# First raw-Bass version of a two-layer pre-norm GNN kernel: one shared schedule of adjacency blocks, split-float matmuls and a pipelined input normalisation

A Trainium2 kernel in raw Bass, reviewed for correctness before it was run.

## The reference

~~~python
import numpy as np
import jax
import jax.numpy as jnp
def _softmax(x, axis=-1):
    return jax.nn.softmax(x, axis=axis)
def _gelu(x):
    return jax.nn.gelu(x, approximate=True)
def _silu(x):
    return jax.nn.silu(x)
def _sigmoid(x):
    return jax.nn.sigmoid(x)
def _layernorm(x, axis=-1, eps=1e-05):
    m = jnp.mean(x, axis=axis, keepdims=True)
    v = jnp.var(x, axis=axis, keepdims=True)
    return (x - m) / jnp.sqrt(v + eps)
def _scatter_add(tgt, idx, src, axis=0):
    return tgt.at[idx].add(src)
def _segment_sum(src, seg, n):
    return jax.ops.segment_sum(src, seg, n)
kernel_name = 'mk_adj_preln_d2_adj_r2_2010b6'
def setup_inputs(seed: int=0):
    np.random.seed(seed)
    _w = jnp.asarray
    def _rec_inputs():
        import jax
        import jax.numpy as jnp
        _gk = jax.random.key(seed)
        x = -0.000929 + 1 * jax.random.normal(jax.random.fold_in(_gk, 1), (8192, 64), jnp.float32)
        _a = jax.random.bernoulli(jax.random.fold_in(_gk, 2), 0.000244141, (8192, 8192))
        _a = jnp.logical_or(_a, jnp.swapaxes(_a, -1, -2))
        _a = jnp.logical_or(_a, jnp.eye(8192, dtype=bool))
        _af = _a.astype(jnp.float32)
        _af = _af * jax.random.uniform(jax.random.fold_in(_gk, 3), (8192, 8192), jnp.float32, 0.05, 1)
        adj = _af
        return (x, adj)
    x, adj = _rec_inputs()
    def _L0_gnn_setup():
        import jax, jax.numpy as jnp
        import numpy as np
        P_DROP = 0.1
        key = jax.random.key(seed)
        k1, k2, k3 = jax.random.split(key, 3)
        N, D = (8192, 64)
        x = jax.random.normal(k1, (N, D), dtype=jnp.float32)
        adj = jax.random.uniform(k2, (N, N), dtype=jnp.float32)
        u = jax.random.uniform(k3, (N, D), dtype=jnp.float32)
        return {'x': x, 'adj': adj, 'u': u}
    _L0_gnn_all = _L0_gnn_setup()
    _L0_gnn_in = {k: v for k, v in _L0_gnn_all.items() if k in ('u',)}
    del _L0_gnn_all
    def _L1_gnn_setup():
        import jax, jax.numpy as jnp
        import numpy as np
        N = 8192
        F_IN = 64
        F_OUT = 64
        key = jax.random.key(seed)
        k1, k2, k3 = jax.random.split(key, 3)
        inp = jax.random.normal(k1, (N, F_IN), dtype=jnp.float32)
        adj = jax.random.uniform(k2, (N, N), dtype=jnp.float32)
        limit = np.sqrt(6.0 / (F_IN + F_OUT)).astype(np.float32)
        W = jax.random.uniform(k3, (F_IN, F_OUT), dtype=jnp.float32, minval=-limit, maxval=limit)
        b = jnp.zeros((F_OUT,), dtype=jnp.float32)
        return {'input': inp, 'adj': adj, 'W': W, 'b': b}
    _L1_gnn_all = _L1_gnn_setup()
    _L1_gnn_in = {k: v for k, v in _L1_gnn_all.items() if k in ('W', 'b')}
    del _L1_gnn_all
    return {'x': x, 'adj': adj, 'L0_gnn_u': _L0_gnn_in['u'], 'L1_gnn_W': _L1_gnn_in['W'], 'L1_gnn_b': _L1_gnn_in['b']}
def reference(x, adj, L0_gnn_u, L1_gnn_W, L1_gnn_b):
    import jax
    import jax.numpy as jnp
    def _L0_gnn_ref(x, adj, u):
        import jax, jax.numpy as jnp
        import numpy as np
        P_DROP = 0.1
        keep = (u >= P_DROP).astype(x.dtype)
        x_drop = x * keep / (1.0 - P_DROP)
        return jnp.matmul(adj, x_drop)
    def _L1_gnn_ref(input, adj, W, b):
        import jax, jax.numpy as jnp
        import numpy as np
        N = 8192
        F_IN = 64
        F_OUT = 64
        h = input @ W
        out = adj @ h + b
        return out
    h = jnp.maximum(_layernorm(x, axis=-1), 0.0)
    x = x + _L0_gnn_ref(h, adj, L0_gnn_u)
    h = jnp.maximum(_layernorm(x, axis=-1), 0.0)
    x = x + _L1_gnn_ref(h, adj, L1_gnn_W, L1_gnn_b)
    return x
_drawn_inputs = setup_inputs
def setup_inputs(seed=0):
    import zlib
    import numpy as np
    out = dict(_drawn_inputs(seed))
    spreads = {'L1_gnn_b': (0.0, 0.1)}
    factors = {}
    for name, (base, spread) in spreads.items():
        noise = np.random.default_rng([zlib.crc32(name.encode()), seed]).standard_normal(out[name].shape)
        drawn = base * np.exp(spread * noise) if base else spread * noise
        out[name] = jnp.asarray(drawn.astype(out[name].dtype))
    for name, factor in factors.items():
        out[name] = (out[name] * factor).astype(out[name].dtype)
    return out
~~~

## The kernel

A first version; none has passed the check yet.

The kernel computes both GNN layers over an 8192 by 8192 adjacency. It streams 512 by 512 blocks so that each lower block serves both layers in one load, and it keeps near-diagonal blocks in SBUF for reuse. Blocks that serve one layer are split into float32r high and low parts, and blocks that serve both go through an fp32 matmul. Sums are kept transposed in six PSUM banks, copied out, then folded and turned back by small matmuls that also apply W. Normalisation and dropout of x run in five groups of growing size, interleaved with the first units so that the matmuls can start early.

~~~python
import concourse.bass as bass
from concourse import mybir
from contextlib import ExitStack
P = 128
N = 8192
D = 64
BLK = 512
BLOCKS = N // BLK
TILES = BLK // P
BAND = 2
SLOTS = 10
CHUNK_TILES = 2
CHUNKS = TILES // CHUNK_TILES
SPLIT_BUFS = 3
COPY_BUFS = 3
H2_BUFS = 3
SUM_BANKS = 6
ROW_BANKS = 2
LEAD = 5
GROUPS = [(0, 1), (1, 2), (2, 4), (4, 8), (8, 16)]
SCRATCH_SLOTS = 4
DROP = 0.1
EPS = 1e-05
class Unit:
    def __init__(self, kind, i, k):
        self.kind = kind
        self.i, self.k = i, k
class Sum:
    def __init__(self, kind, i):
        self.kind, self.i = kind, i
def order_of_units():
    units, row_end = [], {}
    seen = set()
    left_over = []
    for s in range(BLOCKS + 1):
        row = []
        if s < BLOCKS:
            diagonal = [Unit("one", s, k) for k in range(s, min(s + BAND + 1, BLOCKS))]
            right = [Unit("one", s, k) for k in range(s + BAND + 1, BLOCKS)]
            left = [Unit("both", s, k) for k in range(s)]
            row = diagonal + right if s == 0 else right + left[:-1] + diagonal + left[-1:]
        batches = []
        if s > 0:
            for i in range(s - BAND - 1):
                if s == BLOCKS or i % 2 == s % 2:
                    ks = [k for k in range(i + BAND + 1, s) if (i, k) not in seen]
                    seen.update((i, k) for k in ks)
                    batches.append([Unit("two", i, k) for k in ks])
            kept = [[Unit("two", i, s - 1)] for i in range(max(0, s - 1 - BAND), s)]
            batches = kept[:1] + batches[:len(batches) // 2] + kept[1:2] + batches[len(batches) // 2:] + kept[2:]
            if s == BLOCKS:
                batches.sort(key=lambda b: len(b) < 2)
        batches = [b for b in batches if b]
        lead = min(LEAD, len(row))
        spread = batches[:-1] if len(batches) > 4 and s < BLOCKS else batches
        if s == BLOCKS:
            for b in left_over + batches:
                units += b
            break
        units += [u for b in left_over for u in b]
        left_over = batches[len(spread):]
        gaps = len(row) - lead
        done = 0
        for n, u in enumerate(row):
            units.append(u)
            if n >= lead:
                due = len(spread) * (n - lead + 1) // gaps
                while done < due:
                    units += spread[done]
                    done += 1
        row_end[s] = len(units) - 1
        while units[row_end[s]].i != s or units[row_end[s]].kind == "two":
            row_end[s] -= 1
    return units, row_end
def plan():
    units, row_end = order_of_units()
    where = {}
    loads, sums = [], []
    last_use = {}
    for n, u in enumerate(units):
        u.n = n
        last_use[(u.i, u.k), u.kind == "two" and u.k > u.i + BAND] = n
    for n, u in enumerate(units):
        again = u.kind == "two" and u.k > u.i + BAND
        kept = u.kind == "two" and not again
        if kept:
            u.load = where[u.i, u.k]
        else:
            keep = u.kind == "one" and u.k <= u.i + BAND
            load = {"i": u.i, "k": u.k, "last": last_use[(u.i, u.k), False] if keep else n, "index": len(loads)}
            loads.append(load)
            where[u.i, u.k] = u.load = load
    free = [-1] * (SLOTS - SCRATCH_SLOTS) + [BLOCKS] * SCRATCH_SLOTS
    holder = [None] * SLOTS
    uses = [0] * SLOTS
    for load in loads:
        slot = min(range(SLOTS), key=lambda q: free[q])
        load["slot"], load["before"] = slot, holder[slot]
        uses[slot] += 1
        load["arrived"] = 16 * uses[slot]
        load["scratch"] = slot >= SLOTS - SCRATCH_SLOTS and holder[slot] is None
        holder[slot], free[slot] = load, load["last"]
    chunks = both = 0
    for u in units:
        u.first_chunk = chunks
        if u.kind == "both":
            both += 1
        else:
            chunks += CHUNKS
        u.chunks, u.boths = chunks, both
    open_sums = {}
    for u in units:
        if u.kind == "two":
            key = ("band", u.i) if u.k <= u.i + BAND else ("batch", u.i)
        else:
            key = (u.kind, u.i)
        if key[0] == "batch" and key in open_sums and units[open_sums[key].last + 1] is not u:
            del open_sums[key]
        if key not in open_sums:
            open_sums[key] = Sum(*key)
            open_sums[key].first = u.n
            sums.append(open_sums[key])
        u.sum = open_sums[key]
        u.sum.last = u.n
    results = []
    for s in sums:
        if s.kind in ("one", "both"):
            s.at = row_end[s.i]
        else:
            s.at = s.last
    for s, at in row_end.items():
        results.append({"at": at, "row": s, "sums": [q for q in sums if q.kind in ("one", "both") and q.i == s]})
    results += [{"at": q.at, "row": None, "i": q.i, "sums": [q]} for q in sums if q.kind not in ("one", "both")]
    results.sort(key=lambda r: r["at"])
    copies = 0
    for n, r in enumerate(results):
        r["index"] = n
        for q in sorted(r["sums"], key=lambda q: q.last):
            q.copy = copies
            q.result = n
            copies += 1
    bank_free = [(-1, None)] * SUM_BANKS
    for q in sorted(sums, key=lambda q: q.first):
        bank = min(range(SUM_BANKS), key=lambda b: bank_free[b][0])
        q.bank, q.before = bank, bank_free[bank][1]
        assert bank_free[bank][0] < q.first, "more open sums than banks"
        bank_free[bank] = (q.at, q)
    return units, loads, results
def bass_gnn(nc, x, adj, u, w, b, out):
    f32, f32r = mybir.dt.float32, mybir.dt.float32r
    ALU, ACT, AX = mybir.AluOpType, mybir.ActivationFunctionType, mybir.AxisListType
    units, loads, results = plan()
    last_result_of = {}
    for r in results:
        last_result_of[r["row"] if r["row"] is not None else r["i"]] = r["index"]
    copied = {q.copy: q for r in results for q in r["sums"]}
    last_h2_use = {t.k: t for t in units if t.kind == "two"}
    with ExitStack() as ctx:
        def sb(name, shape, dt=f32):
            return ctx.enter_context(nc.sbuf_tensor(name, shape, dt))
        def sem(name):
            return ctx.enter_context(nc.semaphore(name))
        blocks = sb("blocks", [P, SLOTS, TILES * BLK])
        adj_hi = sb("adj_hi", [P, SPLIT_BUFS, CHUNK_TILES * BLK], f32r)
        adj_lo = sb("adj_lo", [P, SPLIT_BUFS, CHUNK_TILES * BLK], f32r)
        xd_split = sb("xd_split", [P, N // P, 2 * D], f32r)
        pair = sb("pair", [P, N // P, 2 * D])
        h2_split = sb("h2_split", [P, H2_BUFS, TILES, 2 * D], f32r)
        rows = sb("rows", [P, N // P, D])
        sums_sb = sb("sums_sb", [P, COPY_BUFS, BLK])
        fold = sb("fold", [P, D])
        fold_w = sb("fold_w", [P, D])
        pair_w = sb("pair_w", [P, 2 * D])
        bias = sb("bias", [P, D])
        eps = sb("eps", [P, 1])
        total = sb("total", [P, N // P])
        square = sb("square", [P, N // P])
        dev = sb("dev", [P, N // P])
        total2 = sb("total2", [P, TILES])
        square2 = sb("square2", [P, TILES])
        dev2 = sb("dev2", [P, TILES])
        centred2 = sb("centred2", [P, TILES, D])
        squares2 = sb("squares2", [P, TILES, D])
        scratch = blocks[:, SLOTS - SCRATCH_SLOTS:SLOTS, :].rearrange("p s n -> p (s n)")
        u_sb = scratch[:, 0:N // P * D].rearrange("p (t d) -> p t d", d=D)
        centred = scratch[:, N // P * D:2 * N // P * D].rearrange("p (t d) -> p t d", d=D)
        banks = ctx.enter_context(nc.psum_tensor("banks", [P, SUM_BANKS, BLK], f32))
        row_banks = ctx.enter_context(nc.psum_tensor("row_banks", [P, ROW_BANKS, BLK], f32))
        block_arrived = [sem(f"block_arrived{n}") for n in range(SLOTS)]
        x_arrived = [sem(f"x_arrived{n}") for n in range(len(GROUPS))]
        u_arrived = [sem(f"u_arrived{n}") for n in range(len(GROUPS))]
        weights_arrived = sem("weights_arrived")
        cleared = sem("cleared")
        constants = sem("constants")
        x_step = sem("x_step")
        x_centred = sem("x_centred")
        x_squared = sem("x_squared")
        x_summed = sem("x_summed")
        x_dev = sem("x_dev")
        keep_ready = sem("keep_ready")
        keep_scaled = sem("keep_scaled")
        xd_ready = sem("xd_ready")
        xd_hi_ready = sem("xd_hi_ready")
        xd_split_ready = sem("xd_split_ready")
        adj_hi_ready = sem("adj_hi_ready")
        adj_lo_ready = sem("adj_lo_ready")
        chunk_used = sem("chunk_used")
        both_used = sem("both_used")
        sum_copied = sem("sum_copied")
        result_ready = sem("result_ready")
        result_used = sem("result_used")
        h2_step = sem("h2_step")
        h2_summed = sem("h2_summed")
        h2_dev = sem("h2_dev")
        h2_ready = sem("h2_ready")
        row_done = sem("row_done")
        stored = sem("stored")
        block = ctx.enter_context(nc.Block())
        def wait_sum_complete(eng, q):
            t = units[q.last]
            if t.kind == "both":
                eng.wait_ge(both_used, t.boths)
            else:
                eng.wait_ge(chunk_used, t.chunks)
        def tiles_of(k):
            return slice(k * TILES, (k + 1) * TILES)
        @block.sync
        def _(sp):
            for load in loads:
                before = load["before"]
                if before is not None:
                    t = units[before["last"]]
                    if t.kind == "both":
                        sp.wait_ge(both_used, t.boths)
                    else:
                        sp.wait_ge(adj_lo_ready, t.chunks)
                elif load["scratch"]:
                    sp.wait_ge(xd_ready, len(GROUPS))
                sp.dma_start(blocks[:, load["slot"], :], adj[load["i"] * BLOCKS + load["k"], :, :])\
                    .then_inc(block_arrived[load["slot"]], 16)
            order = sorted(range(BLOCKS), key=lambda i: last_result_of[i])
            for n, i in enumerate(order):
                sp.wait_ge(row_done, n + 1)
                sp.dma_start(out[:, tiles_of(i), :], rows[:, tiles_of(i), :]).then_inc(stored, 16)
            sp.wait_ge(stored, 16 * BLOCKS)
        @block.gpsimd
        def _(pool):
            nc.gpsimd.memset(eps[:, :], EPS).then_inc(cleared, 1)
            nc.gpsimd.memset(fold[:, :], 0.0).then_inc(cleared, 1)
            nc.gpsimd.memset(pair_w[:, :], 0.0).then_inc(cleared, 1)
            pool.wait_ge(cleared, 3)
            nc.gpsimd.affine_select(out=fold[:, :], in_=fold[:, :], compare_op=ALU.not_equal, fill=1.0,
                                    base=0, pattern=[[-1, D]], channel_multiplier=1).then_inc(cleared, 1)
            nc.gpsimd.affine_select(out=pair_w[:, 0:D], in_=pair_w[:, 0:D], compare_op=ALU.not_equal, fill=1.0,
                                    base=0, pattern=[[-1, D]], channel_multiplier=1).then_inc(cleared, 1)
            pool.wait_ge(cleared, 5)
            nc.gpsimd.affine_select(out=fold[:, :], in_=fold[:, :], compare_op=ALU.not_equal, fill=1.0,
                                    base=-D, pattern=[[-1, D]], channel_multiplier=1).then_inc(constants, 1)
            pool.dma_start(pair_w[D:P, D:2 * D], w).then_inc(weights_arrived, 16)
            pool.dma_start(fold_w[0:D, :], w).then_inc(weights_arrived, 16)
            pool.dma_start(fold_w[D:P, :], w).then_inc(weights_arrived, 16)
            pool.dma_start(bias[:, :], b.rearrange("(a n) -> a n", a=1).to_broadcast([P, D]))\
                .then_inc(weights_arrived, 16)
            for g, (k0, k1) in enumerate(GROUPS):
                t = slice(k0 * TILES, k1 * TILES)
                pool.wait_ge(u_arrived[g], 16)
                nc.gpsimd.tensor_scalar(u_sb[:, t, :], u_sb[:, t, :], DROP, 1.0 / (1.0 - DROP),
                                        ALU.is_ge, ALU.mult).then_inc(keep_ready, 1)
        @block.scalar
        def _(act):
            for g, (k0, k1) in enumerate(GROUPS):
                t = slice(k0 * TILES, k1 * TILES)
                act.dma_start(rows[:, t, :], x[:, t, :]).then_inc(x_arrived[g], 16)
                act.dma_start(u_sb[:, t, :], u[:, t, :]).then_inc(u_arrived[g], 16)
            act.wait_ge(cleared, 1)
            def normalise(g):
                t = slice(GROUPS[g][0] * TILES, GROUPS[g][1] * TILES)
                act.wait_ge(x_centred, g + 1)
                nc.scalar.activation(pair[:, t, D:2 * D], centred[:, t, :], ACT.Square).then_inc(x_squared, 1)
                act.wait_ge(x_summed, g + 1)
                nc.scalar.activation(dev[:, t], square[:, t], ACT.Sqrt, bias=eps[:, 0:1], scale=1.0 / D)\
                    .then_inc(x_dev, 1)
                act.wait_ge(xd_ready, g + 1)
                nc.scalar.activation(xd_split[:, t, 0:D], pair[:, t, 0:D], ACT.Copy).then_inc(xd_hi_ready, 1)
            def split(t):
                act.wait_ge(block_arrived[t.load["slot"]], t.load["arrived"])
                for c in range(CHUNKS):
                    n = t.first_chunk + c
                    if n >= SPLIT_BUFS:
                        act.wait_ge(chunk_used, n - SPLIT_BUFS + 1)
                    nc.scalar.activation(adj_hi[:, n % SPLIT_BUFS, :],
                                         blocks[:, t.load["slot"], c * CHUNK_TILES * BLK:(c + 1) * CHUNK_TILES * BLK],
                                         ACT.Copy).then_inc(adj_hi_ready, 1)
            def copy_out(r):
                for q in sorted(r["sums"], key=lambda q: q.copy):
                    wait_sum_complete(act, q)
                    if q.copy >= COPY_BUFS:
                        act.wait_ge(result_ready, copied[q.copy - COPY_BUFS].result + 1)
                    nc.scalar.activation(sums_sb[:, q.copy % COPY_BUFS, :], banks[:, q.bank, :], ACT.Copy)\
                        .then_inc(sum_copied, 1)
            def deviation(s):
                act.wait_ge(h2_summed, s + 1)
                nc.scalar.activation(dev2[:, :], square2[:, :], ACT.Sqrt, bias=eps[:, 0:1], scale=1.0 / D)\
                    .then_inc(h2_dev, 1)
            for t in units + [None] * 3:
                at = t.n if t else at + 1
                if at in FIRST_UNIT_OF:
                    normalise(FIRST_UNIT_OF[at])
                if t and t.kind != "both":
                    split(t)
                for r in results:
                    if r["at"] + 1 == at:
                        copy_out(r)
                for r in results:
                    if r["at"] + 2 == at and r["row"] is not None:
                        deviation(r["row"])
        @block.vector
        def _(dve):
            steps = [0]
            def link(semaphore, instruction):
                steps[0] += 1
                instruction.then_inc(semaphore, 1)
                dve.wait_ge(semaphore, steps[0])
            def normalise(g):
                k0, k1 = GROUPS[g]
                t = slice(k0 * TILES, k1 * TILES)
                shape = [P, (k1 - k0) * TILES, D]
                dve.wait_ge(x_arrived[g], 16)
                link(x_step, nc.vector.tensor_reduce(total[:, t], rows[:, t, :], AX.X, ALU.add))
                link(x_step, nc.vector.tensor_scalar(total[:, t], total[:, t], -1.0 / D, None, ALU.mult))
                nc.vector.tensor_tensor(centred[:, t, :], rows[:, t, :], total[:, t].unsqueeze(2).to_broadcast(shape),
                                        ALU.add).then_inc(x_centred, 1)
                dve.wait_ge(x_squared, g + 1)
                nc.vector.tensor_reduce(square[:, t], pair[:, t, D:2 * D], AX.X, ALU.add).then_inc(x_summed, 1)
                dve.wait_ge(x_dev, g + 1)
                link(x_step, nc.vector.reciprocal(square[:, t], dev[:, t]))
                dve.wait_ge(keep_ready, g + 1)
                link(x_step, nc.vector.scalar_tensor_tensor(
                    out=centred[:, t, :], in0=centred[:, t, :], scalar=0.0,
                    in1=square[:, t].unsqueeze(2).to_broadcast(shape), op0=ALU.max, op1=ALU.mult))
                nc.vector.tensor_tensor(pair[:, t, 0:D], centred[:, t, :], u_sb[:, t, :], ALU.mult)\
                    .then_inc(xd_ready, 1)
                dve.wait_ge(xd_hi_ready, g + 1)
                nc.vector.tensor_tensor(xd_split[:, t, D:2 * D], pair[:, t, 0:D], xd_split[:, t, 0:D].bitcast(f32),
                                        ALU.subtract).then_inc(xd_split_ready, 1)
            def split(t):
                for c in range(CHUNKS):
                    n = t.first_chunk + c
                    dve.wait_ge(adj_hi_ready, n + 1)
                    nc.vector.tensor_tensor(adj_lo[:, n % SPLIT_BUFS, :],
                                            blocks[:, t.load["slot"], c * CHUNK_TILES * BLK:(c + 1) * CHUNK_TILES * BLK],
                                            adj_hi[:, n % SPLIT_BUFS, :].bitcast(f32), ALU.subtract)\
                        .then_inc(adj_lo_ready, 1)
            h2_steps = [0]
            def link2(instruction):
                h2_steps[0] += 1
                instruction.then_inc(h2_step, 1)
                dve.wait_ge(h2_step, h2_steps[0])
            def row_of_layer_1(r):
                s = r["row"]
                shape = [P, TILES, D]
                mine = rows[:, tiles_of(s), :]
                bank = row_banks[:, r["index"] % ROW_BANKS, :].rearrange("p (t e) -> p t e", e=2 * D)
                dve.wait_ge(result_ready, r["index"] + 1)
                link2(nc.vector.tensor_tensor(mine, mine, bank[:, :, 0:D], ALU.add))
                link2(nc.vector.tensor_reduce(total2[:, :], mine, AX.X, ALU.add))
                link2(nc.vector.tensor_scalar(total2[:, :], total2[:, :], -1.0 / D, None, ALU.mult))
                link2(nc.vector.tensor_tensor(centred2[:, :, :], mine, total2[:, :].unsqueeze(2).to_broadcast(shape),
                                              ALU.add))
                link2(nc.vector.tensor_tensor(squares2[:, :, :], centred2[:, :, :], centred2[:, :, :], ALU.mult))
                nc.vector.tensor_reduce(square2[:, :], squares2[:, :, :], AX.X, ALU.add).then_inc(h2_summed, 1)
                if s > 0:
                    link2(nc.vector.tensor_tensor(mine, mine, bank[:, :, D:2 * D], ALU.add))
                dve.wait_ge(weights_arrived, 64)
                nc.vector.tensor_tensor(mine, mine, bias[:, :].unsqueeze(1).to_broadcast(shape), ALU.add)\
                    .then_inc(result_used, 1)
                dve.wait_ge(h2_dev, s + 1)
                link2(nc.vector.reciprocal(square2[:, :], dev2[:, :]))
                h2 = pair[:, tiles_of(s), D:2 * D]
                split_h2 = h2_split[:, s % H2_BUFS, :, :]
                link2(nc.vector.scalar_tensor_tensor(
                    out=h2, in0=centred2[:, :, :], scalar=0.0,
                    in1=square2[:, :].unsqueeze(2).to_broadcast(shape), op0=ALU.max, op1=ALU.mult))
                if s >= H2_BUFS:
                    dve.wait_ge(chunk_used, last_h2_use[s - H2_BUFS].chunks)
                link2(nc.vector.tensor_copy(split_h2[:, :, 0:D], h2))
                nc.vector.tensor_tensor(split_h2[:, :, D:2 * D], h2, split_h2[:, :, 0:D].bitcast(f32),
                                        ALU.subtract).then_inc(h2_ready, 1)
            def part_of_layer_2(r):
                mine = rows[:, tiles_of(r["i"]), :]
                bank = row_banks[:, r["index"] % ROW_BANKS, 0:TILES * D].rearrange("p (t d) -> p t d", d=D)
                dve.wait_ge(result_ready, r["index"] + 1)
                if r["index"] >= 1:
                    dve.wait_ge(result_used, r["index"])
                done = nc.vector.tensor_tensor(mine, mine, bank, ALU.add)
                done.then_inc(result_used, 1)
                if last_result_of[r["i"]] == r["index"]:
                    dve.wait_ge(result_used, r["index"] + 1)
                    dve.sem_inc(row_done, 1)
            for t in units + [None] * 3:
                at = t.n if t else at + 1
                if at in FIRST_UNIT_OF:
                    normalise(FIRST_UNIT_OF[at])
                if t and t.kind != "both":
                    split(t)
                for r in results:
                    if r["at"] + 2 == at:
                        if r["row"] is not None:
                            row_of_layer_1(r)
                        else:
                            part_of_layer_2(r)
        @block.tensor
        def _(pe):
            def multiply(t):
                q = t.sum
                bank = banks[:, q.bank, :]
                first, last = t.n == q.first, t.n == q.last
                if first and q.before is not None:
                    pe.wait_ge(sum_copied, q.before.copy + 1)
                if t.kind == "one" and t.i == 0:
                    pe.wait_ge(xd_split_ready, GROUP_OF[t.k] + 1)
                if t.kind != "one":
                    pe.wait_ge(h2_ready, t.k + 1)
                if t.kind == "both":
                    pe.wait_ge(block_arrived[t.load["slot"]], t.load["arrived"])
                    for j in range(TILES):
                        done = nc.tensor.matmul(bank, pair[:, t.k * TILES + j, :],
                                                blocks[:, t.load["slot"], j * BLK:(j + 1) * BLK],
                                                start=first and j == 0, stop=last and j == TILES - 1)
                    done.then_inc(both_used, 1)
                    return
                for c in range(CHUNKS):
                    n = t.first_chunk + c
                    pe.wait_ge(adj_lo_ready, n + 1)
                    for jj in range(CHUNK_TILES):
                        j = c * CHUNK_TILES + jj
                        if t.kind == "one":
                            features = xd_split[:, t.k * TILES + j, :]
                        else:
                            features = h2_split[:, t.k % H2_BUFS, j, :]
                        cols = slice(jj * BLK, (jj + 1) * BLK)
                        nc.tensor.matmul(bank, features, adj_hi[:, n % SPLIT_BUFS, cols],
                                         start=first and j == 0, stop=False)
                        done = nc.tensor.matmul(bank, features, adj_lo[:, n % SPLIT_BUFS, cols],
                                                start=False, stop=last and j == TILES - 1)
                    done.then_inc(chunk_used, 1)
            def transpose_out(r):
                if r["index"] == 0:
                    pe.wait_ge(constants, 1)
                    pe.wait_ge(cleared, 5)
                    pe.wait_ge(weights_arrived, 64)
                if r["index"] >= ROW_BANKS:
                    pe.wait_ge(result_used, r["index"] - ROW_BANKS + 1)
                for q in r["sums"]:
                    pe.wait_ge(sum_copied, q.copy + 1)
                bank = row_banks[:, r["index"] % ROW_BANKS, :]
                of = {q.kind: sums_sb[:, q.copy % COPY_BUFS, :] for q in r["sums"]}
                for j in range(TILES):
                    cols = slice(j * P, (j + 1) * P)
                    if r["row"] is None:
                        [only] = of.values()
                        done = nc.tensor.matmul(bank[:, j * D:(j + 1) * D], only[:, cols], fold_w[:, :],
                                                start=True, stop=True)
                    else:
                        at = j * 2 * D
                        if "both" in of:
                            nc.tensor.matmul(bank[:, at:at + 2 * D], of["both"][:, cols], pair_w[:, :],
                                             start=True, stop=False)
                        done = nc.tensor.matmul(bank[:, at:at + D], of["one"][:, cols], fold[:, :],
                                                start="both" not in of, stop=True)
                done.then_inc(result_ready, 1)
            for t in units + [None] * 3:
                at = t.n if t else at + 1
                if t:
                    multiply(t)
                for r in results:
                    if r["at"] + 1 == at:
                        transpose_out(r)
FIRST_UNIT_OF = {max(0, k0 - 1) if k0 != 1 else 1: g for g, (k0, k1) in enumerate(GROUPS)}
GROUP_OF = {k: g for g, (k0, k1) in enumerate(GROUPS) for k in range(k0, k1)}
def kernel(x, adj, L0_gnn_u, L1_gnn_W, L1_gnn_b):
    import numpy as np
    import concourse.bacc as bacc
    from concourse.bass_utils import run_bass_kernel_spmd
    def by_partition(a):
        return np.ascontiguousarray(np.asarray(a).reshape(N // P, P, D).transpose(1, 0, 2))
    blocks = np.ascontiguousarray(
        np.asarray(adj).reshape(BLOCKS, BLK, BLOCKS, TILES, P).transpose(0, 2, 4, 3, 1)
    ).reshape(BLOCKS * BLOCKS, P, TILES * BLK)
    arrays = {"x": by_partition(x), "adj": blocks, "u": by_partition(L0_gnn_u),
              "w": np.ascontiguousarray(L1_gnn_W), "b": np.ascontiguousarray(L1_gnn_b)}
    nc = bacc.Bacc("TRN2", target_bir_lowering=False, num_devices=1)
    args = [nc.dram_tensor(f"in_{name}", a.shape, mybir.dt.from_np(a.dtype), kind="ExternalInput").ap()
            for name, a in arrays.items()]
    out = nc.dram_tensor("out", (P, N // P, D), mybir.dt.float32, kind="ExternalOutput").ap()
    bass_gnn(nc, *args, out)
    r = run_bass_kernel_spmd(nc, [{f"in_{name}": a for name, a in arrays.items()}], core_ids=[0])
    return np.ascontiguousarray(r.results[0]["out"].transpose(1, 0, 2)).reshape(N, D)
~~~

## The check

The check is the build for the chip, then a run in the instruction-level simulator with its race detector on. The run must end, and the outputs must be finite and agree with the reference within bounds. The ways it can end:

A. it passes
B. a data race: two accesses to the same memory (SBUF, PSUM or DRAM) that nothing orders, a PSUM bank conflict among them
C. a semaphore race: a wait that different increments can meet, or an increment or clear that is not ordered with a wait and can change what the wait sees
D. deadlock or hang: instructions wait on each other for ever, whether the build finds the cycle, the simulator stops, or the run times out
E. NaN or inf turns up in an output or on the way
F. wrong values: finite, but they differ from the reference by more than the check allows
G. a read of memory that was never written or still holds another tile's data, or an access out of bounds
H. the build refuses the kernel: no space, an operand or instruction that the hardware rules do not allow, or a check of the builder such as low-precision accumulation
I. the chip stops the program with an error

## The review, before the run

**Input normalisation schedule (least trust).** ACT and DVE both run `if at in FIRST_UNIT_OF: normalise(FIRST_UNIT_OF[at])`, so every group needs a key of its own. The key is `max(0, k0 - 1) if k0 != 1 else 1`, and GROUPS is `[(0, 1), (1, 2), (2, 4), (4, 8), (8, 16)]`.

- k0=0 gives key 0.
- k0=1 gives key 1 by the special case.
- k0=2 gives max(0, 1) = 1.
- k0=4 gives key 3.
- k0=8 gives key 7.

Groups 1 and 2 share key 1 and the later one wins. The dict is `{0: 0, 1: 2, 3: 3, 7: 4}`, so `normalise(1)` is never emitted on either engine.

The semaphores count calls, while the waits use the group number.

- Unit 0 runs `normalise(0)`. `x_centred`, `x_squared`, `x_summed`, `x_dev`, `xd_ready` and `xd_split_ready` all reach 1.
- At unit 1, DVE runs `normalise(2)`. It raises `x_centred` to 2, then stops at `dve.wait_ge(x_squared, g + 1)`, which needs 3 while the value is 1.
- At unit 1, ACT stops at `act.wait_ge(x_centred, g + 1)`, which needs 3 while the value is 2. Nothing else increments either semaphore.
- PE finishes unit 0, then waits for `xd_split_ready >= 2` because `GROUP_OF[1]` is 1. The value stays 1.
- SP issues loads 0 to 5 into slots 0 to 5. Load 6 takes slot 3 and waits for `adj_lo_ready >= 8`. Only two chunks were split.
- Pool finishes, since its loop runs over GROUPS directly.

Four engines are therefore stuck for ever.

**Could something else be reported first?**
- SBUF: blocks 81920, adj_hi and adj_lo 24576, xd_split and pair 65536, h2_split 6144, rows 16384, sums_sb 6144 and about 4.1 KB of small tensors. This is about 204.9 thousand bytes per partition, below the roughly 208 KiB that the Trainium skill's SBUF page gives as usable.
- PSUM: 6 + 2 banks of 2 KiB, exactly eight.
- `assert bank_free[bank][0] < q.first`: open at once are one "one", one "both", at most three bands and one batch. That is at most six, so the assert holds.
- Constants: three memsets, `pool.wait_ge(cleared, 3)`, two selects, then `cleared, 5` before the second select on `fold` and the DMA into `pair_w`. Ordered.
- `weights_arrived`: four DMAs of 16, waited only at 64. Safe.
- x and u loads: one semaphore per group, waited at 16. Safe.
- `u_sb`: Pool rewrites it in place after `u_arrived[g]`, and DVE reads it after `keep_ready`. Safe.
- `normalise(0)`: each same-engine dependence goes through `link` or a round trip through ACT. `centred` is overwritten only after `x_squared`. Safe.
- Unit 0 split: ACT waits for `block_arrived`, DVE for `adj_hi_ready`, PE for `adj_lo_ready`. Chunks 0 and 1 use different buffers. Safe.
- `scratch` overlaps slots 6 to 9. Loads 0 to 5 do not touch it, and the first scratch load waits for `xd_ready, len(GROUPS)`. That count of five could not be reached either.

**Later parts, not reached.**
- Layout: the host transpose gives `[i, k, p, j, r]`, which matches the matmul's contraction over p.
- `fold` is [I; I], `fold_w` is [W; W], and `pair_w` is block diagonal. The algebra is right.
- `start="both" not in of` accumulates onto columns that the "both" matmul has just written, so the written bits are set. Safe.
- `h2_split` reuse waits for `last_h2_use[s - H2_BUFS].chunks`. Batches use k within two rows of its making. Plausible.
- Slots: at most nine kept blocks are live, so a tenth is always free for streaming.

The remaining doubt is a builder rule on some operand or signature, or a race in the few instructions that run before the stall. Neither was found.

A 1%, B 3%, C 1%, D 88%, E 0.5%, F 1%, G 1%, H 4%, I 0.5%.

Forecast: D.

## The result

The version deadlocked.

~~~text
DeadlockException: Deadlock detected!
simulate(): machine quiescent with 12 timeline(s) still parked — deadlock:
  core 0 I-2562: parked on SemWait { wait: SyncWait { sync_type: semaphore, id: 125, ant_name: Some("x_squared"), wait_mode: sem_ge_imm, wait_value: Some(3), wait_reg: None }, receive_overhead_ns: 7 }
  core 0 I-2564: parked on DeviceAcquire { device: Engine { engine: DVE, component: WAIT_STAGE }, role: OTHER, parts: DeviceParts { mask: 65535, mode: 0 } }
  core 0 I-2566: parked on DeviceAcquire { device: Engine { engine: DVE, component: WAIT_STAGE }, role: OTHER, parts: DeviceParts { mask: 65535, mode: 0 } }
  core 0 I-4344: parked on SemWait { wait: SyncWait { sync_type: semaphore, id: 132, ant_name: Some("xd_split_ready"), wait_mode: sem_ge_imm, wait_value: Some(2), wait_reg: None }, receive_overhead_ns: 12 }
  core 0 I-59: parked on SemWait { wait: SyncWait { sync_type: semaphore, id: 134, ant_name: Some("adj_lo_ready"), wait_mode: sem_ge_imm, wait_value: Some(8), wait_reg: None }, receive_overhead_ns: 0 }
  core 0 I-826: parked on SemWait { wait: SyncWait { sync_type: semaphore, id: 124, ant_name: Some("x_centred"), wait_mode: sem_ge_imm, wait_value: Some(3), wait_reg: None }, receive_overhead_ns: 8 }
  core 0 I-828: parked on DeviceAcquire { device: Engine { engine: Activation, component: WAIT_STAGE }, role: OTHER, parts: DeviceParts { mask: 65535, mode: 0 } }
  core 0 I-830: parked on DeviceAcquire { device: Engine { engine: Activation, component: WAIT_STAGE }, role: OTHER, parts: DeviceParts { mask: 65535, mode: 0 } }
  core 0 I-832: parked on DeviceAcquire { device: Engine { engine: Activation, component: WAIT_STAGE }, role: OTHER, parts: DeviceParts { mask: 65535, mode: 0 } }
  core 0 I-834: parked on DeviceAcquire { device: Engine { engine: Activation, component: WAIT_STAGE }, role: OTHER, parts: DeviceParts { mask: 65535, mode: 0 } }
  core 0 I-836: parked on DeviceAcquire { device: Engine { engine: Activation, component: WAIT_STAGE }, role: OTHER, parts: DeviceParts { mask: 65535, mode: 0 } }
  core 0 I-8632: parked on SemWait { wait: SyncWait { sync_type: semaphore, id: 96, ant_name: Some("barrier_Pool_Activation_PE_DVE_SP_gather"), wait_mode: sem_ge_imm, wait_value: Some(4), wait_reg: None }, receive_overhead_ns: 8 }
  Core 0: DVE waits for ACT, ACT waits for DVE.
  Core 0: DVE is stuck at I-2562 (TensorReduce, kernel.py:334): x_squared (Sem125) is 1 and must be >= 3. ACT I-826 (Activation, kernel.py:279) would add 1, but ACT is stuck at it; 2 more instructions would add to it.
[cut]
~~~

## The repair

A later version passed the same check. Against the failing version:

~~~diff
--- before.py
+++ after.py
@@ -17,7 +17,7 @@
 SUM_BANKS = 6
 ROW_BANKS = 2
 LEAD = 5
-GROUPS = [(0, 1), (1, 2), (2, 4), (4, 8), (8, 16)]
+GROUPS = [(0, 1), (1, 4), (4, 8), (8, 16)]
 SCRATCH_SLOTS = 4
 DROP = 0.1
 EPS = 1e-05
@@ -213,7 +213,6 @@
         h2_summed = sem("h2_summed")
         h2_dev = sem("h2_dev")
         h2_ready = sem("h2_ready")
-        row_done = sem("row_done")
         stored = sem("stored")
         block = ctx.enter_context(nc.Block())
         def wait_sum_complete(eng, q):
@@ -239,8 +238,8 @@
                 sp.dma_start(blocks[:, load["slot"], :], adj[load["i"] * BLOCKS + load["k"], :, :])\
                     .then_inc(block_arrived[load["slot"]], 16)
             order = sorted(range(BLOCKS), key=lambda i: last_result_of[i])
-            for n, i in enumerate(order):
-                sp.wait_ge(row_done, n + 1)
+            for i in order:
+                sp.wait_ge(result_used, last_result_of[i] + 1)
                 sp.dma_start(out[:, tiles_of(i), :], rows[:, tiles_of(i), :]).then_inc(stored, 16)
             sp.wait_ge(stored, 16 * BLOCKS)
         @block.gpsimd
@@ -392,11 +391,7 @@
                 dve.wait_ge(result_ready, r["index"] + 1)
                 if r["index"] >= 1:
                     dve.wait_ge(result_used, r["index"])
-                done = nc.vector.tensor_tensor(mine, mine, bank, ALU.add)
-                done.then_inc(result_used, 1)
-                if last_result_of[r["i"]] == r["index"]:
-                    dve.wait_ge(result_used, r["index"] + 1)
-                    dve.sem_inc(row_done, 1)
+                nc.vector.tensor_tensor(mine, mine, bank, ALU.add).then_inc(result_used, 1)
             for t in units + [None] * 3:
                 at = t.n if t else at + 1
                 if at in FIRST_UNIT_OF:
@@ -476,7 +471,7 @@
                 for r in results:
                     if r["at"] + 1 == at:
                         transpose_out(r)
-FIRST_UNIT_OF = {max(0, k0 - 1) if k0 != 1 else 1: g for g, (k0, k1) in enumerate(GROUPS)}
+FIRST_UNIT_OF = {k0 - 1 if k0 > 1 else k0: g for g, (k0, k1) in enumerate(GROUPS)}
 GROUP_OF = {k: g for g, (k0, k1) in enumerate(GROUPS) for k in range(k0, k1)}
 def kernel(x, adj, L0_gnn_u, L1_gnn_W, L1_gnn_b):
     import numpy as np
~~~

## Which parts matter

Each of these was run through the same check:

- only the part of the repair at lines 20 to 20 (from `GROUPS = [(0, 1), (1, 2), (2, 4), (4, 8), (8, 16)]`) of the failing version: passed the check
- only the part of the repair at lines 242 to 243 (from `for n, i in enumerate(order):`) of the failing version: deadlocked, as before
- only the part of the repair at lines 395 to 399 (from `done = nc.vector.tensor_tensor(mine, mine, bank, ALU.add)`) of the failing version: deadlocked, as before
- only the part of the repair at lines 479 to 479 (from `FIRST_UNIT_OF = {max(0, k0 - 1) if k0 != 1 else 1: g for g, (k0, k1) i`) of the failing version: deadlocked, as before

## Why

**Fault.** ACT and DVE start a group's normalisation only through the dict `FIRST_UNIT_OF`, under `if at in FIRST_UNIT_OF:`. Its key is `max(0, k0 - 1) if k0 != 1 else 1`. With `GROUPS = [(0, 1), (1, 2), (2, 4), (4, 8), (8, 16)]` the starts 0, 1, 2, 4, 8 give keys 0, 1, 1, 3, 7. Two groups share key 1, and a dict keeps the last value, so the dict is `{0: 0, 1: 2, 3: 3, 7: 4}`. Group 1 is never normalised on either engine. The waits still use the group number (`g + 1`), as if every earlier group had raised each semaphore once.

**Order of events.** At unit 0 both engines run `normalise(0)`, and `x_centred`, `x_squared` and `xd_split_ready` each reach 1. At unit 1 both run `normalise(2)`.

- In DVE's code, the second increment of `x_centred` comes before `dve.wait_ge(x_squared, g + 1)`. That wait needs 3.
- In ACT's code, `act.wait_ge(x_centred, g + 1)` comes first and also needs 3. Only afterwards would the Square raise `x_squared`, and only to 2.
- The third increment of `x_centred` is in DVE's `normalise(3)`, after DVE's wait. The third of `x_squared` is in ACT's `normalise(3)`, after ACT's wait. Neither is reached.

The tool shows this: "x_squared (Sem125) is 1 and must be >= 3", with ACT I-826 parked on `x_centred` at 3. Its "2 more instructions would add to it" also fits. The Square that ran, I-826 and two more make four, while there are five groups.

The other parked engines follow. PE waits for `xd_split_ready` at 2, because `GROUP_OF[1]` is 1. SP's load 6 reuses slot 3, whose holder is read last by unit 3, so it waits for `adj_lo_ready` at 8. Only unit 0's two chunks were split. Pool has finished its loop and waits at the closing barrier.

**Repair.** The GROUPS line alone passed. With `[(0, 1), (1, 4), (4, 8), (8, 16)]` the old key expression gives 0, 1, 3, 7, all distinct. Each of the four groups is then normalised once and in order, so the counts agree with `g + 1` and with the scratch loads' wait for `len(GROUPS)`. This cures the deadlock for these groups; no wait was loosened.

The new `FIRST_UNIT_OF` line alone deadlocked as before. `k0 - 1 if k0 > 1 else k0` still maps starts 1 and 2 to key 1, so it is the same mapping written more briefly.

The `row_done` edits have nothing to do with this fault. The SP and DVE parts each deadlocked alone, and the GROUPS-only version passed with `row_done` still in place.

**Not settled.** Neither key expression guards against a later GROUPS list with starts at both 1 and 2. Keeping five groups and giving group 2 its own unit, or listing several groups per unit, was not run. The report is cut, so the final value of `x_centred` (2 by the code) is not printed.

## On a chip

A chip would hang too: whatever the timing, the increments that ACT's and DVE's waits at unit 1 need stand behind those same waits in the two engines' programs. This rests on the code, and on the Trainium skill's page "Debugging Trainium Hangs", which names unsatisfiable semaphore waits as a cause of hangs; it was not run on a chip.

## The review in hindsight

The review was right, in both letter and cause. The deciding step was to evaluate `FIRST_UNIT_OF` for all five groups instead of accepting the comprehension as one entry per group. That exposed the shared key 1 and the missing `normalise(1)`.

It then set call counts against group numbers. That predicted DVE's `x_squared` wait of 3 at value 1, ACT's `x_centred` wait of 3, PE's `xd_split_ready` wait of 2 and SP's `adj_lo_ready` wait of 8. All four appear in the tool's report.

It also separated Pool, which loops over GROUPS directly and so finishes, from the engines that go through the dict. No real flaw shows in this part. Some remarks on later code, such as "Plausible" for `h2_split` reuse, were not worked out, but the run stalled long before that code.

## What to carry to other kernels

When a dict comprehension decides which unit starts which piece of work, compute every key and compare the number of entries with the number of items: a collision drops work silently. If waits are numbered by item while semaphores count the calls that ran, one dropped item leaves the counts of later items short of their waits, and two engines that wait on each other's counts, as here, then never catch up. Check a repair the same way: here the rewritten key expression still collided on the old group list, and of the parts run alone only the change of the group list removed the deadlock.
